# A change to a kernel

A Trainium2 kernel in raw Bass. Each change is traced through the code before it is run; then its result is given, and at the end why.

## The inputs

From the reference program:

~~~python
kernel_name = 'mk_gnn_resnorm_d1_gnn_r8_a3c55a'
~~~

The reference program's inputs, by name, type and shape:

~~~text
x: float32 [12500, 128]
src: int32 [400000]
dst: int32 [400000]
edge_attr_4: float32 [400000, 4]
L0_gnn_agg_W: float32 [128, 128]
L0_gnn_agg_b: float32 [128]
L0_gnn_edge_W1: float32 [4, 128]
L0_gnn_edge_b1: float32 [128]
L0_gnn_edge_W2: float32 [128, 1]
L0_gnn_edge_b2: float32 [1]
L0_gnn_upd_W1: float32 [256, 128]
L0_gnn_upd_b1: float32 [128]
L0_gnn_upd_W2: float32 [128, 128]
L0_gnn_upd_b2: float32 [128]
L0_gnn_ln_g: float32 [128]
L0_gnn_ln_b: float32 [128]
L0_gnn_res_W: float32 [128, 128]
~~~

## The kernel

This version passes the check below. Parts that the changes do not touch are left out, as marked.

~~~python
from contextlib import ExitStack
import concourse.bass as bass
from concourse import mybir
def gnn_layer(nc, x, src, dst, edge_attr, agg_w, agg_b, edge_w1, edge_b1, edge_w2, edge_b2,
              upd_w1, upd_b1, upd_w2, upd_b2, ln_g, ln_b, res_w, out):
    F32 = mybir.dt.float32
    BF16 = mybir.dt.bfloat16
    I32 = mybir.dt.int32
    ALU = mybir.AluOpType
    ACT = mybir.ActivationFunctionType
    AX = mybir.AxisListType
    P = 128
    N, D = x.shape
    E, A = edge_attr.shape
    J = 25
    C = E // (P * J)
    W = -(-N // P)
    TAIL = N - (W - 1) * P
    GW = 4
    G = W // GW
    GL = W - G * GW
    S = 5
    T = J // S
    Q = [0, 1, 2, 0, 1, 0]
    KB = T * len(Q) * A
    BANKS = [[g + T * b for b in range(GW)] for g in range(T)] + [[20, 21, 22, 23], [24]]
    HG = len(BANKS)
    DC = D + 1
    EPS = 1e-5
    assert C * P * J == E and C % 2 == 1 and G % 2 == 0 and GL == 2 and J % S == 0
    assert S == GW + 1 and J == sum(map(len, BANKS)) and KB <= P
    z_dram = nc.dram_tensor("z_nodes", [N, D], F32).ap()
    src_c = src.rearrange("(c p j) -> c p j", p=P, j=J)
    dst_c = dst.rearrange("(c p j) -> c p j", p=P, j=J)
    dst_rows = dst.rearrange("(c e) -> c e", e=P * J)
    attr_c = edge_attr.rearrange("(c p j) a -> c p (j a)", p=P, j=J)
    def group_rows(t, i):
        return t[bass.ds(i * (GW * P), GW * P), :].rearrange("(w p) f -> p w f", p=P)
    ctx = ExitStack()
    with ctx:
        def sb(name, shape, dt=F32):
            return ctx.enter_context(nc.sbuf_tensor(name, shape, dt))
        def sem(name):
            return ctx.enter_context(nc.semaphore(name))
        ident = sb("ident", [P, P])
        ident_b = sb("ident_b", [P, P], BF16)
        iota_i = sb("iota_i", [P, P], I32)
        iota_f = sb("iota_f", [P, P])
        base_i = sb("base_i", [P, W], I32)
        base_f = sb("base_f", [P, W])
# ... lines 51 to 61 left out
        w_e2 = sb("w_e2", [P, 1])
# ... lines 63 to 71 left out
        x_in = [sb(f"x_in{p}", [P, GW, D]) for p in range(2)]
        yT = [sb(f"yT{p}", [P, GW * P]) for p in range(2)]
        z_sb = [sb(f"z_sb{p}", [P, GW, D]) for p in range(2)]
        dst_tab = sb("dst_tab", [C, P * J], I32)
        mm_f = sb("mm_f", [C, 2])
        mm_i = sb("mm_i", [C, 2], I32)
        mm_w = sb("mm_w", [C, 2], I32)
        span_f = sb("span_f", [C, 2])
        span_i = sb("span_i", [1, C, 2], I32)
        src_sb = [sb(f"src_sb{p}", [P, J], I32) for p in range(2)]
        dst_sb = [sb(f"dst_sb{p}", [P, J], I32) for p in range(2)]
        attr_sb = [sb(f"attr_sb{p}", [P, J, A]) for p in range(2)]
        attr_r = [sb(f"attr_r{k}", [P, J, A]) for k in range(2)]
        attr_q = [sb(f"attr_q{p}", [P, J, len(Q), A], BF16) for p in range(2)]
        attrT = sb("attrT", [KB, S * P], BF16)
        e_h = [sb(f"e_h{p}", [P, GW * P]) for p in range(2)]
        tanh_e = sb("tanh_e", [P, J])
        e_w = [sb(f"e_w{p}", [P, J]) for p in range(2)]
        dst_f = sb("dst_f", [P, J])
        dst_loc = sb("dst_loc", [P, J])
        ring = sb("ring", [P, J, D])
        msg = [sb(f"msg{p}", [P, J, DC]) for p in range(2)]
        onehot = sb("onehot", [P, J, P])
        acc = sb("acc", [P, W + 1, DC])
        cnt = sb("cnt", [P, W])
        rcnt = sb("rcnt", [P, W])
        agg_n = [msg[p][:, 0:GW, 0:D] for p in range(2)]
        xb = [msg[p][:, GW:2 * GW, 0:D] for p in range(2)]
        ctr = [msg[p][:, 2 * GW:3 * GW, 0:D] for p in range(2)]
        fin = [msg[p][:, 3 * GW:4 * GW, 0:D] for p in range(2)]
        hT = e_h
        res = z_sb
        stats = [[sb(f"stats{k}{p}", [P, GW, 6]) for p in range(2)] for k in range(2)]
        mv = [[sb(f"mv{k}{p}", [P, GW, 2]) for p in range(2)] for k in range(2)]
# ... lines 106 to 108 left out
        banks = [ctx.enter_context(nc.psum_tensor(f"banks{b}", [P, 1024], F32)) for b in range(4)]
        bank = [banks[b // 2][:, (b % 2) * 512:(b % 2) * 512 + 512] for b in range(8)]
        psXT, psA, psZ = bank[0:2], bank[2:4], bank[4:6]
        psAttr, psEw, psHid, psAgg, psTab = bank[0].bitcast(BF16), bank[1], bank[2:4], banks[2], bank[6]
        psU, psH, psN = bank[0:2], bank[2:4], bank[4:6]
        first_in = sem("first_in")
        w_in = sem("w_in")
# ... lines 116 to 119 left out
        pool_const = sem("pool_const")
# ... lines 121 to 129 left out
        z_ready = sem("z_ready")
        z_out = [sem(f"z_out{p}") for p in range(2)]
        tab_step = sem("tab_step")
        span_f_ready = sem("span_f_ready")
        span_mm = sem("span_mm")
        span_ready = sem("span_ready")
        src_in = [sem(f"src_in{p}") for p in range(2)]
        dst_in = [sem(f"dst_in{p}") for p in range(2)]
        attr_in = [sem(f"attr_in{p}") for p in range(2)]
        attr_step = sem("attr_step")
        attr_ready = sem("attr_ready")
# ... lines 141 to 143 left out
        e_h_ready = sem("e_h_ready")
        ew_mm = sem("ew_mm")
        tanh_ready = sem("tanh_ready")
        e_w_ready = sem("e_w_ready")
        dst_f_ready = sem("dst_f_ready")
        gathered = [sem(f"gathered{s}") for s in range(S)]
        scaled = sem("scaled")
        loc_ready = sem("loc_ready")
        onehot_ready = sem("onehot_ready")
        onehot_used = sem("onehot_used")
        chunk_used = sem("chunk_used")
        acc_added = sem("acc_added")
        rcnt_ready = sem("rcnt_ready")
# ... lines 157 to 173 left out
        FIRST_IN = 16 * 3
        WEIGHTS_IN = 16 * 9
        BEFORE_LAST = 16 * (G // 2)
        LO = G * GW * P
        def small(i, least=2):
            return isinstance(i, int) and i < least
        def over_groups(eng, stages):
            lag = max(k for _, k in stages)
            first = lag + 2 + lag % 2
            for t in range(first):
                for f, k in stages:
                    if t >= k:
                        f(t - k, (t - k) % 2)
            with eng.Fori(first, G - 1, 2) as t:
                for odd in range(2):
                    for f, k in stages:
                        f(t + (odd - k), (odd - k) % 2)
            for t in range(G, G + 1 + lag):
                for f, k in stages:
                    if t - k <= G:
                        f(t - k, (t - k) % 2, *([True] if t - k == G else []))
        block = ctx.enter_context(nc.Block())
        @block.sync
        def _(sp):
            def load_x(i, p, last=False):
                if last:
                    sp.wait_ge(tail_zero, 1)
                    sp.dma_start(x_in[p][:, 0, :], x[LO:LO + P, :]).then_inc(x_ready[p], 16)
                    sp.dma_start(x_in[p][0:TAIL, 1, :], x[LO + P:N, :]).then_inc(x_ready[p], 16)
                    return
                if not small(i):
                    sp.wait_ge(xT_mm, i - 1)
                sp.dma_start(x_in[p][:, :, :], group_rows(x, i)).then_inc(x_ready[p], 16)
            def load_attr(c, p):
                if not small(c):
                    sp.wait_ge(attr_ready, c - 1)
                sp.dma_start(attr_sb[p][:, :, :].rearrange("p j a -> p (j a)"),
                             attr_c[bass.ds(c, 1), :, :].rearrange("o p j -> (o p) j")).then_inc(attr_in[p], 16)
            sp.dma_start(w_agg[:, :], agg_w).then_inc(first_in, 16)
            load_x(0, 0)
            load_x(1, 1)
            load_attr(0, 0)
            load_attr(1, 1)
            for i in range(2, 4):
                load_x(i, i % 2)
            R = C // 8 * 8
            sp.dma_start(dst_tab[0:R, :], dst_rows[0:R, :]).then_inc(tab_in, 16)
            sp.dma_start(dst_tab[R:C, :], dst_rows[R:C, :]).then_inc(tab_in, 16)
            with sp.Fori(4, G - 1, 2) as g:
                load_x(g, 0)
                load_x(g + 1, 1)
            load_x(G, 0, last=True)
            def load_src(c, p):
                if not small(c):
                    sp.wait_ge(scaled, S * (c - 1))
                sp.dma_start(src_sb[p][:, :],
                             src_c[bass.ds(c, 1), :, :].rearrange("o p j -> (o p) j")).then_inc(src_in[p], 16)
            def load_dst(c, p):
                if not small(c):
                    sp.wait_ge(dst_f_ready, c - 1)
                sp.dma_start(dst_sb[p][:, :],
                             dst_c[bass.ds(c, 1), :, :].rearrange("o p j -> (o p) j")).then_inc(dst_in[p], 16)
            for p in range(2):
                load_src(p, p)
                load_dst(p, p)
            load_attr(2, 0)
            load_attr(3, 1)
            with sp.Fori(2, C - 4, 2) as c:
                for p in range(2):
                    load_attr(c + (2 + p), p)
                    load_src(c + p, p)
                    load_dst(c + p, p)
            load_attr(C - 1, 0)
            for c in range(C - 3, C):
                load_src(c, c % 2)
                load_dst(c, c % 2)
            def load_xo(i, p, last=False):
                if not small(i):
                    sp.wait_ge(xb_ready, i - 1)
                if last:
                    sp.dma_start(x_in[p][:, 0, :], x[LO:LO + P, :]).then_inc(xo_in[p], 16)
                    sp.dma_start(x_in[p][0:TAIL, 1, :], x[LO + P:N, :]).then_inc(xo_in[p], 16)
                else:
                    sp.dma_start(x_in[p][:, :, :], group_rows(x, i)).then_inc(xo_in[p], 16)
# ... lines 258 to 269 left out
        def _(pool):
            nc.gpsimd.memset(ident[:, :], 0.0).then_inc(pool_const, 1)
            pool.wait_ge(pool_const, 1)
            nc.gpsimd.affine_select(out=ident[:, :], in_=ident[:, :], compare_op=ALU.not_equal, fill=1.0, base=0,
                                    pattern=[[-1, P]], channel_multiplier=1).then_inc(pool_const, 1)
            nc.gpsimd.iota(iota_i[:, :], [[1, P]], base=0, channel_multiplier=0).then_inc(pool_const, 1)
            nc.gpsimd.iota(base_i[:, :], [[P, W]], base=0, channel_multiplier=0).then_inc(pool_const, 1)
            nc.gpsimd.memset(minus_half[:, :], -0.5).then_inc(pool_const, 1)
            for p in range(2):
                nc.gpsimd.memset(msg[p][:, :, D:DC], 1.0).then_inc(pool_const, 1)
            nc.gpsimd.memset(acc[:, :, :], 0.0).then_inc(pool_const, 1)
            pool.wait_ge(z_out[0], BEFORE_LAST + 32)
            pool.wait_ge(z_out[1], BEFORE_LAST)
            count = pool.alloc_register("segments_read")
            pool.reg_mov(count, 0)
            def gather_chunk(c, p):
                pool.wait_ge(src_in[p], 8 * (c - p) + 16)
                for s in range(S):
                    if not small(c, 1):
                        pool.reg_add(count, count, 1)
                        pool.wait_ge(pool_const, 5)
                        pool.wait_ge(scaled, count)
                    for j in range(s * T, s * T + T):
                        nc.gpsimd.indirect_dma_start(
                            out=ring[:, j, :], out_offset=None, in_=z_dram[:, :],
                            in_offset=bass.IndirectOffsetOnAxis(ap=src_sb[p][:, j:j + 1], axis=0),
                        ).then_inc(gathered[s], 16)
            gather_chunk(0, 0)
            gather_chunk(1, 1)
            with pool.Fori(2, C - 2, 2) as c:
                gather_chunk(c, 0)
                gather_chunk(c + 1, 1)
            gather_chunk(C - 1, 0)
            def shift_x(i, p, last=False):
                nw = GL if last else GW
                pool.wait_ge(xo_in[p], (BEFORE_LAST + 32) if last else 8 * (i - p) + 16)
                if not small(i):
                    pool.wait_ge(r_ready, i - 1)
                nc.gpsimd.tensor_tensor(xb[p][:, 0:nw, :], x_in[p][:, 0:nw, :],
                                        b_row[:, :].unsqueeze(1).to_broadcast([P, nw, D]),
                                        ALU.add).then_inc(xb_ready, 1)
            def inv_std(k):
                def stage(i, p, last=False):
                    nw = GL if last else GW
                    pool.wait_ge(var_ready[k], i + 1)
                    if k == 1 and not small(i):
                        pool.wait_ge(res_ready, i - 1)
                    nc.gpsimd.tensor_tensor(rstd[k][p][:, 0:nw], var_e[k][p][:, 0:nw], minus_half[:, 0:nw],
                                            ALU.pow).then_inc(rstd_ready[k], 1)
                return stage
            pool.wait_ge(rcnt_ready, 2)
            over_groups(pool, [(inv_std(0), 1), (inv_std(1), 2), (shift_x, 0)])
        @block.scalar
        def _(act):
# ... lines 324 to 359 left out
            def edge_step(c, p):
                later = not small(c, 1)
                act.wait_ge(attr_mm, c + 1)
                if later:
                    act.wait_ge(hid_mm, HG * c)
                nc.scalar.copy(attrT[:, :], psAttr[0:KB, 0:S * P]).then_inc(attrT_ready, 1)
                for g in range(HG):
                    n = len(BANKS[g]) * P
                    act.wait_ge(hid_mm, HG * c + g + 1)
                    if g >= 2:
                        act.wait_ge(ew_mm, HG * c + g - 1)
                    elif later:
                        act.wait_ge(ew_mm, HG * c)
                    nc.scalar.activation(e_h[g % 2][:, 0:n], psHid[g % 2][:, 0:n], ACT.Silu,
                                         bias=b_e1[:, :]).then_inc(e_h_ready, 1)
                act.wait_ge(ew_mm, HG * c + HG)
                nc.scalar.activation(tanh_e[:, :], psEw[:, 0:J], ACT.Tanh, bias=b_e2h[:, :],
                                     scale=0.5).then_inc(tanh_ready, 1)
                act.wait_ge(tanh_ready, c + 1)
                nc.scalar.activation(e_w[p][:, :], tanh_e[:, :], ACT.Copy, bias=0.5, scale=0.5).then_inc(e_w_ready, 1)
            def scale_step(c, p):
                act.wait_ge(e_w_ready, c + 1)
                if not small(c):
                    act.wait_ge(chunk_used, c - 1)
                for s in range(S):
                    act.wait_ge(gathered[s], (c + 1) * (16 * T))
                    for j in range(s * T, s * T + T):
                        ins = nc.scalar.activation(msg[p][:, j, 0:D], ring[:, j, :], ACT.Copy,
                                                   scale=e_w[p][:, j:j + 1])
                    ins.then_inc(scaled, 1)
            edge_step(0, 0)
            edge_step(1, 1)
# ... lines 392 to 435 left out
        def _(pe):
# ... lines 437 to 464 left out
            def edge_net(c, p):
                later = not small(c, 1)
                pe.wait_ge(attr_ready, c + 1)
                if later:
                    pe.wait_ge(attrT_ready, c)
                for b in range(S):
                    mm = nc.tensor.transpose(psAttr[0:KB, b * P:b * P + P],
                                             attr_q[p][:, b * T:b * T + T, :, :].rearrange("p t q a -> p (t q a)"),
                                             ident_b[:, :])
                mm.then_inc(attr_mm, 1)
                pe.wait_ge(attrT_ready, c + 1)
                if later:
                    pe.wait_ge(e_h_ready, HG * c)
                def hidden(g):
                    to = psHid[g % 2]
                    if g < T:
                        mm = nc.tensor.matmul(to[:, 0:GW * P], w_e1b[:, g, :], attrT[:, 0:GW * P],
                                              start=True, stop=True)
                    else:
                        for n, j in enumerate(BANKS[g]):
                            mm = nc.tensor.matmul(to[:, n * P:n * P + P], w_e1b[:, j % T, :],
                                                  attrT[:, (j // T) * P:(j // T) * P + P], start=True, stop=True)
                    mm.then_inc(hid_mm, 1)
                hidden(0)
                hidden(1)
                if later:
                    pe.wait_ge(tanh_ready, c)
                for g in range(HG):
                    pe.wait_ge(e_h_ready, HG * c + g + 1)
                    for n, j in enumerate(BANKS[g]):
                        mm = nc.tensor.matmul(psEw[:, j:j + 1], e_h[g % 2][:, n * P:n * P + P],
                                              w_e2[:, :], start=True, stop=True)
                    mm.then_inc(ew_mm, 1)
                    if g + 2 < HG:
                        hidden(g + 2)
            visit = pe.alloc_register("pe_visit")
            pe.reg_mov(visit, 0)
            win = [pe.alloc_register("pe_win_lo"), pe.alloc_register("pe_win_hi")]
            def aggregate(c, p):
                pe.wait_ge(scaled, S * c + S)
                pe.load(win, span_i[0:1, bass.ds(c, 1), :])
                lo = pe.snap(win[0], min_val=0, max_val=W - 1)
                hi = pe.snap(win[1], min_val=1, max_val=W)
                with pe.Fori(lo, hi, 1) as w:
                    v = pe.snap(visit, min_val=0, max_val=W * C)
                    pe.wait_ge(acc_added, v + 1)
                    for s in range(S):
                        pe.wait_ge(onehot_ready, v * S + s + 1)
                        for j in range(s * T, s * T + T):
                            mm = nc.tensor.matmul(psAgg[:, bass.ds((v % 2) * 512, DC)], onehot[:, j, :],
                                                  msg[p][:, j, :], start=(j == 0), stop=(j == J - 1))
                        mm.then_inc(onehot_used, 1)
                    pe.reg_add(visit, visit, 1)
                pe.wait_ge(onehot_used, pe.snap(visit, min_val=0, max_val=W * C) * S + S)
                pe.sem_inc(chunk_used, 1)
            edge_net(0, 0)
            edge_net(1, 1)
            pe.wait_ge(span_f_ready, 2)
            for k in range(2):
                mm = nc.tensor.matmul(psTab[0:1, k * P:k * P + C], span_f[:, k:k + 1], ident[0:C, 0:C],
                                      start=True, stop=True)
            mm.then_inc(span_mm, 1)
            pe.wait_ge(span_ready, 2)
            edge_net(2, 0)
            aggregate(0, 0)
            edge_net(3, 1)
            aggregate(1, 1)
            with pe.Fori(3, C - 3, 2) as c:
                edge_net(c + 1, 0)
                aggregate(c - 1, 0)
                edge_net(c + 2, 1)
                aggregate(c, 1)
            edge_net(C - 1, 0)
            aggregate(C - 3, 0)
            aggregate(C - 2, 1)
            aggregate(C - 1, 0)
            def update1(i, p, last=False):
                nw = GL if last else GW
                pe.wait_ge(agg_ready, i + 1)
                if not small(i):
                    pe.wait_ge(u_ready, i - 1)
                nc.tensor.matmul(psU[p][:, 0:nw * P], w_u1x[:, :], xT[:, bass.ds(i * (GW * P), nw * P)],
                                 start=True, stop=False)
                for w in range(nw):
                    mm = nc.tensor.matmul(psU[p][:, w * P:w * P + P], agg_n[p][:, w, :], ident[:, :],
                                          start=False, stop=(w == nw - 1))
                mm.then_inc(u_mm, 1)
# ... lines 552 to 560 left out
            def transpose_h(i, p, last=False):
                pe.wait_ge(hT_ready, i + 1)
                if not small(i):
                    pe.wait_ge(ctr_ready, i - 1)
                for w in range(GL if last else GW):
                    mm = nc.tensor.transpose(psN[p][:, w * P:w * P + P], hT[p][:, w * P:w * P + P], ident[:, :])
                mm.then_inc(n_mm, 1)
            over_groups(pe, [(update1, 0), (update2, 1), (transpose_h, 2)])
        @block.vector
        def _(dve):
            nc.vector.memset(w_e1b[:, :, :], 0.0).then_inc(w_e1_split, 1)
            dve.wait_ge(w_e1_in, 32)
            nc.vector.tensor_copy(w_e1p[0][:, :], w_e1[:, :]).then_inc(tab_step, 1)
            dve.wait_ge(tab_step, 1)
            nc.vector.tensor_tensor(w_e1r[0][:, :], w_e1[:, :], w_e1p[0][:, :], ALU.subtract).then_inc(w_e1_split, 1)
            dve.wait_ge(w_e1_split, 2)
            nc.vector.tensor_copy(w_e1p[1][:, :], w_e1r[0][:, :]).then_inc(w_e1_split, 1)
# ... lines 578 to 581 left out
            nc.vector.tensor_copy(w_e1p[2][:, :], w_e1r[1][:, :]).then_inc(w_e1_split, 1)
            dve.wait_ge(pool_const, 4)
            nc.vector.tensor_copy(ident_b[:, :], ident[:, :]).then_inc(dve_const, 1)
            nc.vector.tensor_copy(iota_f[:, :], iota_i[:, :]).then_inc(dve_const, 1)
            nc.vector.tensor_copy(base_f[:, :], base_i[:, :]).then_inc(dve_const, 1)
            nc.vector.tensor_scalar(b_e2h[:, :], b_e2[:, :], 0.5, None, ALU.mult).then_inc(dve_const, 1)
            def split_attr(c, p):
                a, q = attr_sb[p], attr_q[p]
                def copies(k):
                    return [P, J, k, A]
                dve.wait_ge(attr_in[p], 8 * (c - p) + 16)
                if not small(c):
                    dve.wait_ge(attr_mm, c - 1)
                nc.vector.tensor_copy(q[:, :, 0:3, :], a[:, :, :].unsqueeze(2).to_broadcast(copies(3))).then_inc(attr_step, 1)
                dve.wait_ge(attr_step, c * 4 + 1)
                nc.vector.tensor_tensor(attr_r[0][:, :, :], a[:, :, :], q[:, :, 0, :], ALU.subtract).then_inc(attr_step, 1)
                dve.wait_ge(attr_step, c * 4 + 2)
                nc.vector.tensor_copy(q[:, :, 3:5, :], attr_r[0][:, :, :].unsqueeze(2).to_broadcast(copies(2))).then_inc(attr_step, 1)
                dve.wait_ge(attr_step, c * 4 + 3)
                nc.vector.tensor_tensor(attr_r[1][:, :, :], attr_r[0][:, :, :], q[:, :, 3, :], ALU.subtract).then_inc(attr_step, 1)
                dve.wait_ge(attr_step, c * 4 + 4)
                nc.vector.tensor_copy(q[:, :, 5, :], attr_r[1][:, :, :]).then_inc(attr_ready, 1)
# ... lines 604 to 616 left out
                nc.vector.tensor_copy(z_sb[p][:, 0:nw, :].rearrange("p w f -> p (w f)"),
                                      psZ[p][:, 0:nw * P]).then_inc(z_ready, 1)
            over_groups(dve, [(evacuate_xT, 0), (evacuate_z, 2)])
            dve.wait_ge(tab_in, 32)
            nc.vector.tensor_reduce(mm_f[:, 0:1], dst_tab[:, :], AX.X, ALU.min).then_inc(tab_step, 1)
            nc.vector.tensor_reduce(mm_f[:, 1:2], dst_tab[:, :], AX.X, ALU.max).then_inc(tab_step, 1)
            dve.wait_ge(tab_step, 3)
            nc.vector.tensor_copy(mm_i[:, :], mm_f[:, :]).then_inc(tab_step, 1)
            dve.wait_ge(tab_step, 4)
            nc.vector.tensor_scalar(mm_w[:, :], mm_i[:, :], P.bit_length() - 1, None,
                                    ALU.arith_shift_right).then_inc(tab_step, 1)
            dve.wait_ge(tab_step, 5)
            nc.vector.tensor_copy(span_f[:, 0:1], mm_w[:, 0:1]).then_inc(span_f_ready, 1)
            nc.vector.tensor_scalar(span_f[:, 1:2], mm_w[:, 1:2], 1, None, ALU.add).then_inc(span_f_ready, 1)
            nc.vector.memset(psAgg[:, 512:512 + DC], 0.0).then_inc(dve_const, 1)
            dve.wait_ge(span_mm, 1)
            for k in range(2):
                nc.vector.tensor_copy(span_i[0:1, :, k], psTab[0:1, k * P:k * P + C]).then_inc(span_ready, 1)
            dve.wait_ge(dve_const, 5)
            dve.wait_ge(pool_const, 8)
            dve.sem_inc(onehot_used, S)
            dve.sem_inc(acc_added, 1)
            visit = dve.alloc_register("dve_visit")
            dve.reg_mov(visit, 0)
            before = dve.alloc_register("dve_window_before")
            dve.reg_mov(before, W)
            win = [dve.alloc_register("dve_win_lo"), dve.alloc_register("dve_win_hi")]
            def add_before(v, own=False):
                window = dve.snap(before, min_val=0, max_val=W)
                to = acc[:, bass.ds(window, 1), :].rearrange("p o f -> p (o f)")
                dve.wait_ge(onehot_used, v * S + S)
                dve.wait_ge(acc_added, v + 1)
                if own:
                    dve.wait_ge(onehot_ready, v * S + S)
                nc.vector.tensor_tensor(to, to, psAgg[:, bass.ds(((v + 1) % 2) * 512, DC)],
                                        ALU.add).then_inc(acc_added, 1)
            def visit_windows(c, p):
                dve.wait_ge(dst_in[p], 8 * (c - p) + 16)
                nc.vector.tensor_copy(dst_f[:, :], dst_sb[p][:, :]).then_inc(dst_f_ready, 1)
                dve.wait_ge(dst_f_ready, c + 1)
                dve.load(win, span_i[0:1, bass.ds(c, 1), :])
                lo = dve.snap(win[0], min_val=0, max_val=W - 1)
                hi = dve.snap(win[1], min_val=1, max_val=W)
                with dve.Fori(lo, hi, 1) as w:
                    v = dve.snap(visit, min_val=0, max_val=W * C)
                    nc.vector.tensor_scalar(dst_loc[:, :], dst_f[:, :], base_f[:, bass.ds(w, 1)], None,
                                            ALU.subtract).then_inc(loc_ready, 1)
                    dve.wait_ge(loc_ready, v + 1)
                    for s in range(S):
                        t = slice(s * T, s * T + T)
                        dve.wait_ge(onehot_used, v * S + s + 1)
                        nc.vector.tensor_tensor(onehot[:, t, :], iota_f[:, :].unsqueeze(1).to_broadcast([P, T, P]),
                                                dst_loc[:, t].unsqueeze(2).to_broadcast([P, T, P]),
                                                ALU.is_equal).then_inc(onehot_ready, 1)
                    add_before(v, own=True)
                    dve.reg_mov(before, w)
                    dve.reg_add(visit, visit, 1)
            split_attr(2, 0)
            split_attr(3, 1)
            dve.wait_ge(span_ready, 2)
            visit_windows(0, 0)
            with dve.Fori(1, C - 5, 2) as c:
                split_attr(c + 3, 0)
                visit_windows(c, 1)
                split_attr(c + 4, 1)
                visit_windows(c + 1, 0)
            split_attr(C - 1, 0)
            for c in range(C - 4, C):
                visit_windows(c, c % 2)
            v = dve.snap(visit, min_val=0, max_val=W * C)
            add_before(v)
            dve.wait_ge(acc_added, v + 2)
            nc.vector.tensor_scalar(cnt[:, :], acc[:, 0:W, D], 1.0, None, ALU.max).then_inc(rcnt_ready, 1)
            dve.wait_ge(rcnt_ready, 1)
            nc.vector.reciprocal(rcnt[:, :], cnt[:, :]).then_inc(rcnt_ready, 1)
            def windows(last):
                return range(GL if last else GW)
# ... lines 694 to 710 left out
            def aggregate_stats(k, p, last):
                for w in windows(last):
                    ins = nc.vector.bn_aggr(mv[k][p][:, w, :], stats[k][p][:, w, :])
                ins.then_inc(mv_ready[k], 1)
# ... lines 715 to 771 left out
_INS = ['x', 'src', 'dst', 'edge_attr_4', 'L0_gnn_agg_W', 'L0_gnn_agg_b', 'L0_gnn_edge_W1', 'L0_gnn_edge_b1',
        'L0_gnn_edge_W2', 'L0_gnn_edge_b2', 'L0_gnn_upd_W1', 'L0_gnn_upd_b1', 'L0_gnn_upd_W2', 'L0_gnn_upd_b2',
        'L0_gnn_ln_g', 'L0_gnn_ln_b', 'L0_gnn_res_W']
def kernel(**inputs):
# ... lines 776 to 781 left out
    for name in _INS:
        a = _np.ascontiguousarray(inputs[name])
        arrays[f"in_{name}_dram"] = a
        args.append(nc.dram_tensor(f"in_{name}_dram", a.shape, _mybir.dt.from_np(a.dtype), kind="ExternalInput").ap())
    shape = _np.shape(inputs["x"])
    args.append(nc.dram_tensor("out_dram", shape, _mybir.dt.float32, kind="ExternalOutput").ap())
# ... lines 788 to 791 left out
~~~

## The check

Each version is built for the chip and then run in the instruction-level simulator with its race detector on. The run must end, and the outputs must be finite and agree with the reference within bounds. A version can fail by a data race, a semaphore race, a deadlock, NaN or inf, wrong values, a read of memory that it has not written, or a refusal by the build. The simulator fills memory that was never written with NaN and refuses most reads of bytes that still belong to an earlier tile.

## Change 1, to the kernel above

~~~diff
--- before.py
+++ after.py
@@ -30,8 +30,8 @@
     assert C * P * J == E and C % 2 == 1 and G % 2 == 0 and GL == 2 and J % S == 0
     assert S == GW + 1 and J == sum(map(len, BANKS)) and KB <= P
     z_dram = nc.dram_tensor("z_nodes", [N, D], F32).ap()
-    src_c = src.rearrange("(c p j) -> c p j", p=P, j=J)
-    dst_c = dst.rearrange("(c p j) -> c p j", p=P, j=J)
+    src_c = src.rearrange("(c j p) -> c j p", p=P, j=J)
+    dst_c = dst.rearrange("(c j p) -> c j p", p=P, j=J)
     dst_rows = dst.rearrange("(c e) -> c e", e=P * J)
     attr_c = edge_attr.rearrange("(c p j) a -> c p (j a)", p=P, j=J)
     def group_rows(t, i):
@@ -72,34 +72,34 @@
         x_in = [sb(f"x_in{p}", [P, GW, D]) for p in range(2)]
         yT = [sb(f"yT{p}", [P, GW * P]) for p in range(2)]
         z_sb = [sb(f"z_sb{p}", [P, GW, D]) for p in range(2)]
-        dst_tab = sb("dst_tab", [C, P * J], I32)
-        mm_f = sb("mm_f", [C, 2])
-        mm_i = sb("mm_i", [C, 2], I32)
-        mm_w = sb("mm_w", [C, 2], I32)
-        span_f = sb("span_f", [C, 2])
-        span_i = sb("span_i", [1, C, 2], I32)
+        mm_f = sb("mm_f", [C, S, 2])
+        mm_i = sb("mm_i", [C, S, 2], I32)
+        mm_w = sb("mm_w", [C, S, 2], I32)
+        span_i = sb("span_i", [1, C, S * 2], I32)
+        idx_rows = [sb(f"idx_rows{p}", [2 * J, P], I32) for p in range(2)]
+        idx_f = sb("idx_f", [2 * J, P])
         src_sb = [sb(f"src_sb{p}", [P, J], I32) for p in range(2)]
-        dst_sb = [sb(f"dst_sb{p}", [P, J], I32) for p in range(2)]
         attr_sb = [sb(f"attr_sb{p}", [P, J, A]) for p in range(2)]
         attr_r = [sb(f"attr_r{k}", [P, J, A]) for k in range(2)]
         attr_q = [sb(f"attr_q{p}", [P, J, len(Q), A], BF16) for p in range(2)]
         attrT = sb("attrT", [KB, S * P], BF16)
-        e_h = [sb(f"e_h{p}", [P, GW * P]) for p in range(2)]
+        e_h = sb("e_h", [P, J * P])
         tanh_e = sb("tanh_e", [P, J])
         e_w = [sb(f"e_w{p}", [P, J]) for p in range(2)]
-        dst_f = sb("dst_f", [P, J])
-        dst_loc = sb("dst_loc", [P, J])
+        dst_f = [sb(f"dst_f{p}", [P, J]) for p in range(2)]
         ring = sb("ring", [P, J, D])
-        msg = [sb(f"msg{p}", [P, J, DC]) for p in range(2)]
+        msg = sb("msg", [P, J, DC])
         onehot = sb("onehot", [P, J, P])
+        dst_tab = onehot.bitcast(I32)[0:C, :, :].rearrange("c j p -> c (j p)")
         acc = sb("acc", [P, W + 1, DC])
         cnt = sb("cnt", [P, W])
         rcnt = sb("rcnt", [P, W])
-        agg_n = [msg[p][:, 0:GW, 0:D] for p in range(2)]
-        xb = [msg[p][:, GW:2 * GW, 0:D] for p in range(2)]
-        ctr = [msg[p][:, 2 * GW:3 * GW, 0:D] for p in range(2)]
-        fin = [msg[p][:, 3 * GW:4 * GW, 0:D] for p in range(2)]
-        hT = e_h
+        free = [msg, ring]
+        agg_n = [free[p][:, 0:GW, 0:D] for p in range(2)]
+        xb = [free[p][:, GW:2 * GW, 0:D] for p in range(2)]
+        ctr = [free[p][:, 2 * GW:3 * GW, 0:D] for p in range(2)]
+        fin = [free[p][:, 3 * GW:4 * GW, 0:D] for p in range(2)]
+        hT = [e_h[:, p * GW * P:(p + 1) * GW * P] for p in range(2)]
         res = z_sb
         stats = [[sb(f"stats{k}{p}", [P, GW, 6]) for p in range(2)] for k in range(2)]
         mv = [[sb(f"mv{k}{p}", [P, GW, 2]) for p in range(2)] for k in range(2)]
@@ -109,7 +109,7 @@
         banks = [ctx.enter_context(nc.psum_tensor(f"banks{b}", [P, 1024], F32)) for b in range(4)]
         bank = [banks[b // 2][:, (b % 2) * 512:(b % 2) * 512 + 512] for b in range(8)]
         psXT, psA, psZ = bank[0:2], bank[2:4], bank[4:6]
-        psAttr, psEw, psHid, psAgg, psTab = bank[0].bitcast(BF16), bank[1], bank[2:4], banks[2], bank[6]
+        psAttr, psEw, psHid, psAgg, psIdx = bank[0].bitcast(BF16), bank[1], bank[2:4], banks[2], bank[6]
         psU, psH, psN = bank[0:2], bank[2:4], bank[4:6]
         first_in = sem("first_in")
         w_in = sem("w_in")
@@ -130,11 +130,13 @@
         z_ready = sem("z_ready")
         z_out = [sem(f"z_out{p}") for p in range(2)]
         tab_step = sem("tab_step")
-        span_f_ready = sem("span_f_ready")
-        span_mm = sem("span_mm")
-        span_ready = sem("span_ready")
-        src_in = [sem(f"src_in{p}") for p in range(2)]
-        dst_in = [sem(f"dst_in{p}") for p in range(2)]
+        windows_ready = sem("windows_ready")
+        span_in = sem("span_in")
+        idx_in = [sem(f"idx_in{p}") for p in range(2)]
+        idx_f_ready = sem("idx_f_ready")
+        idx_mm = sem("idx_mm")
+        src_ready = sem("src_ready")
+        dst_ready = sem("dst_ready")
         attr_in = [sem(f"attr_in{p}") for p in range(2)]
         attr_step = sem("attr_step")
         attr_ready = sem("attr_ready")
@@ -145,12 +147,10 @@
         ew_mm = sem("ew_mm")
         tanh_ready = sem("tanh_ready")
         e_w_ready = sem("e_w_ready")
-        dst_f_ready = sem("dst_f_ready")
         gathered = [sem(f"gathered{s}") for s in range(S)]
         scaled = sem("scaled")
-        loc_ready = sem("loc_ready")
         onehot_ready = sem("onehot_ready")
-        onehot_used = sem("onehot_used")
+        sums_ready = sem("sums_ready")
         chunk_used = sem("chunk_used")
         acc_added = sem("acc_added")
         rcnt_ready = sem("rcnt_ready")
@@ -209,6 +209,12 @@
                     sp.wait_ge(attr_ready, c - 1)
                 sp.dma_start(attr_sb[p][:, :, :].rearrange("p j a -> p (j a)"),
                              attr_c[bass.ds(c, 1), :, :].rearrange("o p j -> (o p) j")).then_inc(attr_in[p], 16)
+            def load_idx(c, p):
+                if not small(c):
+                    sp.wait_ge(idx_f_ready, c - 1)
+                for k, rows in enumerate((src_c, dst_c)):
+                    sp.dma_start(idx_rows[p][k * J:k * J + J, :],
+                                 rows[bass.ds(c, 1), :, :].rearrange("o j p -> (o j) p")).then_inc(idx_in[p], 16)
             sp.dma_start(w_agg[:, :], agg_w).then_inc(first_in, 16)
             load_x(0, 0)
             load_x(1, 1)
@@ -216,6 +222,8 @@
             load_attr(1, 1)
             for i in range(2, 4):
                 load_x(i, i % 2)
+            load_idx(0, 0)
+            load_idx(1, 1)
             R = C // 8 * 8
             sp.dma_start(dst_tab[0:R, :], dst_rows[0:R, :]).then_inc(tab_in, 16)
             sp.dma_start(dst_tab[R:C, :], dst_rows[R:C, :]).then_inc(tab_in, 16)
@@ -223,30 +231,18 @@
                 load_x(g, 0)
                 load_x(g + 1, 1)
             load_x(G, 0, last=True)
-            def load_src(c, p):
-                if not small(c):
-                    sp.wait_ge(scaled, S * (c - 1))
-                sp.dma_start(src_sb[p][:, :],
-                             src_c[bass.ds(c, 1), :, :].rearrange("o p j -> (o p) j")).then_inc(src_in[p], 16)
-            def load_dst(c, p):
-                if not small(c):
-                    sp.wait_ge(dst_f_ready, c - 1)
-                sp.dma_start(dst_sb[p][:, :],
-                             dst_c[bass.ds(c, 1), :, :].rearrange("o p j -> (o p) j")).then_inc(dst_in[p], 16)
-            for p in range(2):
-                load_src(p, p)
-                load_dst(p, p)
+            sp.wait_ge(windows_ready, 2)
+            sp.dma_start(span_i[:, :, :], mm_w[:, :, :].rearrange("c s k -> c (s k)")).then_inc(span_in, 16)
             load_attr(2, 0)
             load_attr(3, 1)
-            with sp.Fori(2, C - 4, 2) as c:
+            load_idx(2, 0)
+            load_idx(3, 1)
+            with sp.Fori(4, C - 2, 2) as c:
                 for p in range(2):
-                    load_attr(c + (2 + p), p)
-                    load_src(c + p, p)
-                    load_dst(c + p, p)
+                    load_attr(c + p, p)
+                    load_idx(c + p, p)
             load_attr(C - 1, 0)
-            for c in range(C - 3, C):
-                load_src(c, c % 2)
-                load_dst(c, c % 2)
+            load_idx(C - 1, 0)
             def load_xo(i, p, last=False):
                 if not small(i):
                     sp.wait_ge(xb_ready, i - 1)
@@ -275,15 +271,14 @@
             nc.gpsimd.iota(iota_i[:, :], [[1, P]], base=0, channel_multiplier=0).then_inc(pool_const, 1)
             nc.gpsimd.iota(base_i[:, :], [[P, W]], base=0, channel_multiplier=0).then_inc(pool_const, 1)
             nc.gpsimd.memset(minus_half[:, :], -0.5).then_inc(pool_const, 1)
-            for p in range(2):
-                nc.gpsimd.memset(msg[p][:, :, D:DC], 1.0).then_inc(pool_const, 1)
+            nc.gpsimd.memset(msg[:, :, D:DC], 1.0).then_inc(pool_const, 1)
             nc.gpsimd.memset(acc[:, :, :], 0.0).then_inc(pool_const, 1)
             pool.wait_ge(z_out[0], BEFORE_LAST + 32)
             pool.wait_ge(z_out[1], BEFORE_LAST)
             count = pool.alloc_register("segments_read")
             pool.reg_mov(count, 0)
             def gather_chunk(c, p):
-                pool.wait_ge(src_in[p], 8 * (c - p) + 16)
+                pool.wait_ge(src_ready, c + 1)
                 for s in range(S):
                     if not small(c, 1):
                         pool.reg_add(count, count, 1)
@@ -366,25 +361,23 @@
                 for g in range(HG):
                     n = len(BANKS[g]) * P
                     act.wait_ge(hid_mm, HG * c + g + 1)
-                    if g >= 2:
-                        act.wait_ge(ew_mm, HG * c + g - 1)
-                    elif later:
-                        act.wait_ge(ew_mm, HG * c)
-                    nc.scalar.activation(e_h[g % 2][:, 0:n], psHid[g % 2][:, 0:n], ACT.Silu,
+                    first, step = BANKS[g][0], T if g < T else 1
+                    to = e_h[:, :].rearrange("f (p j) -> f j p", j=J)[:, first:BANKS[g][-1] + 1:step, :]
+                    nc.scalar.activation(to, psHid[g % 2][:, 0:n].rearrange("f (j p) -> f j p", p=P), ACT.Silu,
                                          bias=b_e1[:, :]).then_inc(e_h_ready, 1)
-                act.wait_ge(ew_mm, HG * c + HG)
+                act.wait_ge(ew_mm, c + 1)
                 nc.scalar.activation(tanh_e[:, :], psEw[:, 0:J], ACT.Tanh, bias=b_e2h[:, :],
                                      scale=0.5).then_inc(tanh_ready, 1)
                 act.wait_ge(tanh_ready, c + 1)
                 nc.scalar.activation(e_w[p][:, :], tanh_e[:, :], ACT.Copy, bias=0.5, scale=0.5).then_inc(e_w_ready, 1)
             def scale_step(c, p):
                 act.wait_ge(e_w_ready, c + 1)
-                if not small(c):
-                    act.wait_ge(chunk_used, c - 1)
+                if not small(c, 1):
+                    act.wait_ge(chunk_used, c)
                 for s in range(S):
                     act.wait_ge(gathered[s], (c + 1) * (16 * T))
                     for j in range(s * T, s * T + T):
-                        ins = nc.scalar.activation(msg[p][:, j, 0:D], ring[:, j, :], ACT.Copy,
+                        ins = nc.scalar.activation(msg[:, j, 0:D], ring[:, j, :], ACT.Copy,
                                                    scale=e_w[p][:, j:j + 1])
                     ins.then_inc(scaled, 1)
             edge_step(0, 0)
@@ -489,53 +482,53 @@
                 hidden(1)
                 if later:
                     pe.wait_ge(tanh_ready, c)
-                for g in range(HG):
-                    pe.wait_ge(e_h_ready, HG * c + g + 1)
-                    for n, j in enumerate(BANKS[g]):
-                        mm = nc.tensor.matmul(psEw[:, j:j + 1], e_h[g % 2][:, n * P:n * P + P],
-                                              w_e2[:, :], start=True, stop=True)
-                    mm.then_inc(ew_mm, 1)
-                    if g + 2 < HG:
-                        hidden(g + 2)
+                for g in range(2, HG):
+                    pe.wait_ge(e_h_ready, HG * c + g - 1)
+                    hidden(g)
+                pe.wait_ge(e_h_ready, HG * c + HG)
+                for j in range(J):
+                    mm = nc.tensor.matmul(psEw[:, j:j + 1], e_h[:, j * P:j * P + P], w_e2[:, :], start=True, stop=True)
+                mm.then_inc(ew_mm, 1)
+            def transpose_idx(c, p):
+                pe.wait_ge(idx_f_ready, c + 1)
+                if not small(c, 1):
+                    pe.wait_ge(dst_ready, c)
+                nc.tensor.transpose(psIdx[:, 0:2 * J], idx_f[:, :], ident[0:2 * J, 0:2 * J]).then_inc(idx_mm, 1)
             visit = pe.alloc_register("pe_visit")
             pe.reg_mov(visit, 0)
-            win = [pe.alloc_register("pe_win_lo"), pe.alloc_register("pe_win_hi")]
+            win = [pe.alloc_register(f"pe_win{n}") for n in range(2 * S)]
             def aggregate(c, p):
-                pe.wait_ge(scaled, S * c + S)
                 pe.load(win, span_i[0:1, bass.ds(c, 1), :])
-                lo = pe.snap(win[0], min_val=0, max_val=W - 1)
-                hi = pe.snap(win[1], min_val=1, max_val=W)
-                with pe.Fori(lo, hi, 1) as w:
-                    v = pe.snap(visit, min_val=0, max_val=W * C)
-                    pe.wait_ge(acc_added, v + 1)
-                    for s in range(S):
-                        pe.wait_ge(onehot_ready, v * S + s + 1)
+                for s in range(S):
+                    pe.wait_ge(scaled, S * c + s + 1)
+                    lo = pe.snap(win[2 * s], min_val=0, max_val=W - 1)
+                    hi = pe.snap(win[2 * s + 1], min_val=1, max_val=W)
+                    with pe.Fori(lo, hi, 1):
+                        v = pe.snap(visit, min_val=0, max_val=W * C * S)
+                        pe.wait_ge(acc_added, v + 1)
+                        pe.wait_ge(onehot_ready, v + 1)
                         for j in range(s * T, s * T + T):
                             mm = nc.tensor.matmul(psAgg[:, bass.ds((v % 2) * 512, DC)], onehot[:, j, :],
-                                                  msg[p][:, j, :], start=(j == 0), stop=(j == J - 1))
-                        mm.then_inc(onehot_used, 1)
-                    pe.reg_add(visit, visit, 1)
-                pe.wait_ge(onehot_used, pe.snap(visit, min_val=0, max_val=W * C) * S + S)
+                                                  msg[:, j, :], start=(j == s * T), stop=(j == s * T + T - 1))
+                        mm.then_inc(sums_ready, 1)
+                        pe.reg_add(visit, visit, 1)
+                pe.wait_ge(sums_ready, pe.snap(visit, min_val=0, max_val=W * C * S) + 1)
                 pe.sem_inc(chunk_used, 1)
+            transpose_idx(0, 0)
+            transpose_idx(1, 1)
             edge_net(0, 0)
             edge_net(1, 1)
-            pe.wait_ge(span_f_ready, 2)
-            for k in range(2):
-                mm = nc.tensor.matmul(psTab[0:1, k * P:k * P + C], span_f[:, k:k + 1], ident[0:C, 0:C],
-                                      start=True, stop=True)
-            mm.then_inc(span_mm, 1)
-            pe.wait_ge(span_ready, 2)
-            edge_net(2, 0)
+            pe.wait_ge(span_in, 16)
+            transpose_idx(2, 0)
             aggregate(0, 0)
-            edge_net(3, 1)
-            aggregate(1, 1)
-            with pe.Fori(3, C - 3, 2) as c:
+            with pe.Fori(1, C - 4, 2) as c:
+                transpose_idx(c + 2, 1)
                 edge_net(c + 1, 0)
-                aggregate(c - 1, 0)
+                aggregate(c, 1)
+                transpose_idx(c + 3, 0)
                 edge_net(c + 2, 1)
-                aggregate(c, 1)
+                aggregate(c + 1, 0)
             edge_net(C - 1, 0)
-            aggregate(C - 3, 0)
             aggregate(C - 2, 1)
             aggregate(C - 1, 0)
             def update1(i, p, last=False):
@@ -585,6 +578,8 @@
             nc.vector.tensor_copy(iota_f[:, :], iota_i[:, :]).then_inc(dve_const, 1)
             nc.vector.tensor_copy(base_f[:, :], base_i[:, :]).then_inc(dve_const, 1)
             nc.vector.tensor_scalar(b_e2h[:, :], b_e2[:, :], 0.5, None, ALU.mult).then_inc(dve_const, 1)
+            visit = dve.alloc_register("dve_visit")
+            dve.reg_mov(visit, 0)
             def split_attr(c, p):
                 a, q = attr_sb[p], attr_q[p]
                 def copies(k):
@@ -617,73 +612,87 @@
                 nc.vector.tensor_copy(z_sb[p][:, 0:nw, :].rearrange("p w f -> p (w f)"),
                                       psZ[p][:, 0:nw * P]).then_inc(z_ready, 1)
             over_groups(dve, [(evacuate_xT, 0), (evacuate_z, 2)])
+            def convert_idx(c, p):
+                dve.wait_ge(idx_in[p], 16 * (c - p) + 32)
+                if not small(c, 1):
+                    dve.wait_ge(idx_mm, c)
+                nc.vector.tensor_copy(idx_f[:, :], idx_rows[p][:, :]).then_inc(idx_f_ready, 1)
+            def take_idx(c, p):
+                dve.wait_ge(idx_mm, c + 1)
+                if not small(c):
+                    dve.wait_ge(scaled, S * (c - 1))
+                nc.vector.tensor_copy(src_sb[p][:, :], psIdx[:, 0:J]).then_inc(src_ready, 1)
+                if not small(c):
+                    dve.wait_ge(onehot_ready, dve.snap(visit, min_val=0, max_val=W * C * S))
+                nc.vector.tensor_copy(dst_f[p][:, :], psIdx[:, J:2 * J]).then_inc(dst_ready, 1)
+            convert_idx(0, 0)
+            take_idx(0, 0)
+            convert_idx(1, 1)
+            take_idx(1, 1)
+            convert_idx(2, 0)
             dve.wait_ge(tab_in, 32)
-            nc.vector.tensor_reduce(mm_f[:, 0:1], dst_tab[:, :], AX.X, ALU.min).then_inc(tab_step, 1)
-            nc.vector.tensor_reduce(mm_f[:, 1:2], dst_tab[:, :], AX.X, ALU.max).then_inc(tab_step, 1)
+            segments = dst_tab.rearrange("c (s e) -> c s e", s=S)
+            nc.vector.tensor_reduce(mm_f[:, :, 0], segments, AX.X, ALU.min).then_inc(tab_step, 1)
+            nc.vector.tensor_reduce(mm_f[:, :, 1], segments, AX.X, ALU.max).then_inc(tab_step, 1)
             dve.wait_ge(tab_step, 3)
-            nc.vector.tensor_copy(mm_i[:, :], mm_f[:, :]).then_inc(tab_step, 1)
+            nc.vector.tensor_copy(mm_i[:, :, :], mm_f[:, :, :]).then_inc(tab_step, 1)
             dve.wait_ge(tab_step, 4)
-            nc.vector.tensor_scalar(mm_w[:, :], mm_i[:, :], P.bit_length() - 1, None,
-                                    ALU.arith_shift_right).then_inc(tab_step, 1)
-            dve.wait_ge(tab_step, 5)
-            nc.vector.tensor_copy(span_f[:, 0:1], mm_w[:, 0:1]).then_inc(span_f_ready, 1)
-            nc.vector.tensor_scalar(span_f[:, 1:2], mm_w[:, 1:2], 1, None, ALU.add).then_inc(span_f_ready, 1)
+            nc.vector.tensor_scalar(mm_w[:, :, :], mm_i[:, :, :], P.bit_length() - 1, None,
+                                    ALU.arith_shift_right).then_inc(windows_ready, 1)
+            dve.wait_ge(windows_ready, 1)
+            nc.vector.tensor_scalar(mm_w[:, :, 1], mm_w[:, :, 1], 1, None, ALU.add).then_inc(windows_ready, 1)
             nc.vector.memset(psAgg[:, 512:512 + DC], 0.0).then_inc(dve_const, 1)
-            dve.wait_ge(span_mm, 1)
-            for k in range(2):
-                nc.vector.tensor_copy(span_i[0:1, :, k], psTab[0:1, k * P:k * P + C]).then_inc(span_ready, 1)
             dve.wait_ge(dve_const, 5)
-            dve.wait_ge(pool_const, 8)
-            dve.sem_inc(onehot_used, S)
+            dve.wait_ge(pool_const, 7)
+            dve.sem_inc(sums_ready, 1)
             dve.sem_inc(acc_added, 1)
-            visit = dve.alloc_register("dve_visit")
-            dve.reg_mov(visit, 0)
             before = dve.alloc_register("dve_window_before")
             dve.reg_mov(before, W)
-            win = [dve.alloc_register("dve_win_lo"), dve.alloc_register("dve_win_hi")]
-            def add_before(v, own=False):
+            win = [dve.alloc_register(f"dve_win{n}") for n in range(2 * S)]
+            seg_free = [dve.alloc_register(f"dve_segment_free{s}") for s in range(S)]
+            for s in range(S):
+                dve.reg_mov(seg_free[s], 1)
+            def add_before(v):
                 window = dve.snap(before, min_val=0, max_val=W)
                 to = acc[:, bass.ds(window, 1), :].rearrange("p o f -> p (o f)")
-                dve.wait_ge(onehot_used, v * S + S)
+                dve.wait_ge(sums_ready, v + 1)
                 dve.wait_ge(acc_added, v + 1)
-                if own:
-                    dve.wait_ge(onehot_ready, v * S + S)
                 nc.vector.tensor_tensor(to, to, psAgg[:, bass.ds(((v + 1) % 2) * 512, DC)],
                                         ALU.add).then_inc(acc_added, 1)
             def visit_windows(c, p):
-                dve.wait_ge(dst_in[p], 8 * (c - p) + 16)
-                nc.vector.tensor_copy(dst_f[:, :], dst_sb[p][:, :]).then_inc(dst_f_ready, 1)
-                dve.wait_ge(dst_f_ready, c + 1)
                 dve.load(win, span_i[0:1, bass.ds(c, 1), :])
-                lo = dve.snap(win[0], min_val=0, max_val=W - 1)
-                hi = dve.snap(win[1], min_val=1, max_val=W)
-                with dve.Fori(lo, hi, 1) as w:
-                    v = dve.snap(visit, min_val=0, max_val=W * C)
-                    nc.vector.tensor_scalar(dst_loc[:, :], dst_f[:, :], base_f[:, bass.ds(w, 1)], None,
-                                            ALU.subtract).then_inc(loc_ready, 1)
-                    dve.wait_ge(loc_ready, v + 1)
-                    for s in range(S):
-                        t = slice(s * T, s * T + T)
-                        dve.wait_ge(onehot_used, v * S + s + 1)
-                        nc.vector.tensor_tensor(onehot[:, t, :], iota_f[:, :].unsqueeze(1).to_broadcast([P, T, P]),
-                                                dst_loc[:, t].unsqueeze(2).to_broadcast([P, T, P]),
-                                                ALU.is_equal).then_inc(onehot_ready, 1)
-                    add_before(v, own=True)
-                    dve.reg_mov(before, w)
-                    dve.reg_add(visit, visit, 1)
+                dve.wait_ge(dst_ready, c + 1)
+                for s in range(S):
+                    lo = dve.snap(win[2 * s], min_val=0, max_val=W - 1)
+                    hi = dve.snap(win[2 * s + 1], min_val=1, max_val=W)
+                    t = slice(s * T, s * T + T)
+                    with dve.Fori(lo, hi, 1) as w:
+                        v = dve.snap(visit, min_val=0, max_val=W * C * S)
+                        dve.wait_ge(sums_ready, dve.snap(seg_free[s], min_val=1, max_val=W * C * S + 1))
+                        nc.vector.scalar_tensor_tensor(
+                            onehot[:, t, :], iota_f[:, :].unsqueeze(1).to_broadcast([P, T, P]),
+                            base_f[:, bass.ds(w, 1)], dst_f[p][:, t].unsqueeze(2).to_broadcast([P, T, P]),
+                            ALU.add, ALU.is_equal).then_inc(onehot_ready, 1)
+                        add_before(v)
+                        dve.reg_mov(before, w)
+                        dve.reg_add(visit, visit, 1)
+                        dve.reg_add(seg_free[s], visit, 1)
             split_attr(2, 0)
-            split_attr(3, 1)
-            dve.wait_ge(span_ready, 2)
+            dve.wait_ge(span_in, 16)
             visit_windows(0, 0)
-            with dve.Fori(1, C - 5, 2) as c:
+            with dve.Fori(1, C - 4, 2) as c:
+                take_idx(c + 1, 0)
+                convert_idx(c + 2, 1)
+                split_attr(c + 2, 1)
+                visit_windows(c, 1)
+                take_idx(c + 2, 1)
+                convert_idx(c + 3, 0)
                 split_attr(c + 3, 0)
-                visit_windows(c, 1)
-                split_attr(c + 4, 1)
                 visit_windows(c + 1, 0)
-            split_attr(C - 1, 0)
-            for c in range(C - 4, C):
-                visit_windows(c, c % 2)
-            v = dve.snap(visit, min_val=0, max_val=W * C)
+            take_idx(C - 1, 0)
+            visit_windows(C - 2, 1)
+            visit_windows(C - 1, 0)
+            v = dve.snap(visit, min_val=0, max_val=W * C * S)
             add_before(v)
             dve.wait_ge(acc_added, v + 2)
             nc.vector.tensor_scalar(cnt[:, :], acc[:, 0:W, D], 1.0, None, ALU.max).then_inc(rcnt_ready, 1)
~~~

### Trace

1. The diff in order.
   - `src_c`, `dst_c` become `(c j p)`, so column j holds edges j*128 to j*128+127.
   - Buffers: `dst_tab` aliases `onehot`; `mm_f`, `mm_i`, `mm_w` become [C, 5, 2]; `span_i` becomes [1, C, 10]. `idx_rows[2]` and `idx_f` are new, `dst_f` is doubled, and `e_h` and `msg` become single. The late views use `msg` and `ring`.
   - PSUM: `psTab` becomes `psIdx`, still bank 6.
   - Semaphores: new `windows_ready`, `span_in`, `idx_in`, `idx_f_ready`, `idx_mm`, `src_ready`, `dst_ready`, `sums_ready`; the span, `dst_in`, `src_in`, `dst_f_ready`, `loc_ready` and `onehot_used` ones are gone.
   - SP: `load_idx`, a wait on `windows_ready`, a DMA into `span_i`, new loop bounds.
   - Pool: one memset fewer, wait on `src_ready`.
   - ScalarE: strided `e_h` writes, `ew_mm` counted per chunk, `chunk_used` c.
   - PE: 25 columns at once, `transpose_idx`, a window loop per segment, new chunk loop.
   - VectorE: `convert_idx`, `take_idx`, per-segment table, `seg_free`, new chunk loop.

2. Does the strided `e_h` still give the weight of the right edge? The write view `f (p j) -> f j p` puts attribute column j, partition p at p*25+j, which is the edge number in the chunk. PE reads `e_h[:, j*P:j*P + P]`, so `psEw[m, j]` belongs to edge j*128+m. `src_c` uses the same order. For g=1, `BANKS[1]` = [1, 6, 11, 16] and the slice is 1:17:5, four columns; g=5 gives 20:24:1, g=6 gives 24:25:1. The layout agrees.

3. The waits on `ew_mm` inside the g loop are gone. Can ScalarE overwrite `e_h` of chunk c-1 under PE's reads? `edge_step(c-1)` itself waits `act.wait_ge(ew_mm, c+1)` in its own c, i.e. ew_mm >= c for chunk c-1, and that increment sits on the last of the 25 matmuls. Matmuls complete in program order by the Trainium skill's TensorEngine page, so the whole buffer has been read. `hidden(g)` for g=2 waits e_h_ready >= 7c+1, the activation of g=0, which frees `psHid[0]`; g=6 waits 7c+5, the activation of g=4. No overlap there.

4. `dst_tab` on `onehot`: bytes per partition 25*128*4 = 12800 and 3200*4 = 12800. The first `onehot` write follows `dve.wait_ge(tab_step, 3)`, which covers both reductions (1 from the weight split, 2 and 3 from them). No write lands under a read. Space shrinks: a separate 12800-byte table and one `msg` go, one larger `e_h` comes.

5. `psIdx`: [50, 128] transposed to [128, 50] in bank 6. `transpose_idx(1)` waits dst_ready >= 1, so `take_idx(0)` has read both halves. `convert_idx(1)` waits idx_mm >= 1 before overwriting `idx_f`. Ordered.

6. `idx_in` counts: each `load_idx` adds 2*16 = 32 to its parity. `convert_idx(c, p)` waits 16*(c-p)+32: c=0 needs idx_in[0] >= 32, c=1 needs idx_in[1] >= 32, c=2 needs idx_in[0] >= 64. The numbers match the loads. The remaining question is when `load_idx(2, 0)` is issued.

7. The SP stream after the x loads: `load_idx(0, 0)`, `load_idx(1, 1)`, the two `dst_tab` DMAs, the x loop, `load_x(G, 0, last=True)`, then
   `sp.wait_ge(windows_ready, 2)`, the `span_i` DMA, `load_attr(2, 0)`, `load_attr(3, 1)`, and only then `load_idx(2, 0)`.
   Before that wait idx_in[0] can hold 32 and no more.

8. The VectorE stream after `over_groups`: `convert_idx(0, 0)`, `take_idx(0, 0)`, `convert_idx(1, 1)`, `take_idx(1, 1)`, `convert_idx(2, 0)`, `dve.wait_ge(tab_in, 32)`, the reductions, then the two increments of `windows_ready`.
   - convert 0: idx_in[0] = 32, passes; idx_f_ready = 1.
   - PE transposes, idx_mm = 1; take 0 sets src_ready and dst_ready to 1.
   - convert 1: idx_in[1] = 32, idx_mm = 1, passes. PE waits dst_ready >= 1 and transposes, idx_mm = 2; take 1 passes.
   - convert 2: `dve.wait_ge(idx_in[p], 16 * (c - p) + 32)` is idx_in[0] >= 64, while the value is 32.
   
9. Does anything else raise idx_in[0] or windows_ready? `idx_in` is incremented only in `load_idx` on SP. `windows_ready` is incremented only by the shift and the add on `mm_w`, both later in VectorE's own program than convert 2. Waits on one engine's stream are met in order, so the add cannot pass the blocked wait. SP holds at windows_ready >= 2 with value 0, VectorE holds at idx_in[0] >= 64 with value 32. This is a closed cycle on every schedule and for any input.

10. The chunk loops. `Fori(lo, hi, 1)` with hi = last window + 1 shows an exclusive end. On PE, `Fori(1, C - 4, 2)` with C odd, for example C = 15, runs c = 1, 3, 5, 7, 9. The last trip does `edge_net(10)`, `aggregate(9)`, `edge_net(11)`, `aggregate(10)`; afterwards come `edge_net(14)`, `aggregate(13)`, `aggregate(14)`. Chunks 12 and 13 have no `edge_net`, and 11 and 12 no `aggregate`. VectorE's loop skips the matching visits. `edge_net(14)` waits attr_ready >= 15 although VectorE's printed splits stop at chunk 12, so the end of the chunk phase would stall as well. It is met later than step 9.

11. Earlier build risks: the `span_i` DMA pairs [1, C, 10] with [C, 10], equal in elements but not in rank; the Trainium skill does not say whether the builder minds. `onehot.bitcast(I32)` is taken on the tensor rather than a slice; also unstated. `scalar_tensor_tensor` has two SBUF tensor inputs and a scalar, all starting at partition 0, which is legal. ScalarE's middle lines and the node stage are left out; neither could supply the missing increments in printed code, since `idx_in` is new and its users are all in the diff.

12. Weighing. The index and weight layouts and the buffer reuse before the stall hold. The first fault is the certain cycle of steps 7 to 9, between SP's wait on `windows_ready` and VectorE's early `convert_idx(2, 0)`; the short loops of step 10 would stall later. The forecast is a deadlock, with a build refusal of the rank mismatch as the small alternative.

Verdict before the run: it deadlocks (chance of passing: 2 in 100).

### Result

The version deadlocked.

~~~text
DeadlockException: Deadlock detected!
simulate(): machine quiescent with 5 timeline(s) still parked — deadlock:
  Core 0: SP waits for DVE, DVE waits for SP.
  The program has branches, so an instruction said to be still to come may never run.
  Core 0: SP is stuck at I-98 (DMACopy, kernel.py:235): windows_ready (Sem121) is 0 and must be >= 2. DVE I-3068 (TensorScalarPtr, kernel.py:640) would add 1, but comes 5 instructions after I-3060, where DVE is stuck; 1 more instruction would add to it.
  Core 0: DVE is stuck at I-3060 (EventSemaphore, just before kernel.py:619): idx_in0 (Sem123) is 32 and must be >= 64. SP I-104 (DMACopy, kernel.py:216) would add 16, but comes 3 instructions after I-98, where SP is stuck; 5 more instructions would add to it.
  Core 0: ACT is stuck at I-934 (EventSemaphore, just before kernel.py:360): attr_mm (Sem133) is 2 and must be >= 3. PE I-1916 (Matmult, kernel.py:464) would add 1, but comes 75 instructions after I-1727, where PE is stuck; 2 more instructions would add to it.
  Core 0: PL is stuck at I-421 (RegisterAlu, just before kernel.py:288): src_ready (Sem127) is 2 and must be >= 3. DVE I-3332 (TensorCopy, kernel.py:624) would add 1, but comes 87 instructions after I-3060, where DVE is stuck; 2 more instructions would add to it.
  Core 0: PE is stuck at I-1727 (EventSemaphore, just before kernel.py:496): span_in (Sem122) is 0 and must be >= 16. SP I-98 (DMACopy, kernel.py:235) would add 16, but SP is stuck at it.
~~~

## Trying a fix

Steps 7 to 9 found it: SP holds at `windows_ready` 0 of 2, DVE at `idx_in0` 32 of 64. `load_idx(2, 0)` must precede SP's wait. Step 10's loop ends leave chunks C-4 and C-3 unprocessed on both engines; both ends need `C - 2`.

~~~diff
--- before.py
+++ after.py
@@ -232,9 +232,9 @@
                 load_x(g + 1, 1)
             load_x(G, 0, last=True)
+            load_idx(2, 0)
             sp.wait_ge(windows_ready, 2)
             sp.dma_start(span_i[:, :, :], mm_w[:, :, :].rearrange("c s k -> c (s k)")).then_inc(span_in, 16)
             load_attr(2, 0)
             load_attr(3, 1)
-            load_idx(2, 0)
             load_idx(3, 1)
             with sp.Fori(4, C - 2, 2) as c:
@@ -522,5 +522,5 @@
             transpose_idx(2, 0)
             aggregate(0, 0)
-            with pe.Fori(1, C - 4, 2) as c:
+            with pe.Fori(1, C - 2, 2) as c:
                 transpose_idx(c + 2, 1)
                 edge_net(c + 1, 0)
@@ -681,5 +681,5 @@
             dve.wait_ge(span_in, 16)
             visit_windows(0, 0)
-            with dve.Fori(1, C - 4, 2) as c:
+            with dve.Fori(1, C - 2, 2) as c:
                 take_idx(c + 1, 0)
                 convert_idx(c + 2, 1)
~~~

The early load needs only `idx_f_ready` 1, which conversion 0 supplies, so `idx_in0` reaches 64 before the table work. With C odd the last loop trip is C-4: it transposes through C-1, runs `edge_net` through C-2 and aggregates through C-3, and the tail does the rest. SP's loop already matches. The risk lies in ScalarE's left-out chunk loop and node stage, whose order against the single `msg` and `e_h` cannot be read here. Chance of passing: 84 in 100.

The patched version passed the check.

The run confirms that `load_idx(2, 0)` ahead of SP's wait ends the cycle; the patched version was not run on a chip. It cures the fault and gives up nothing of the change. Moving the wait and the `span_i` DMA below `load_idx(3, 1)` would also do. The cause's "unprocessed on both engines" is inexact: PE skips `edge_net` for C-3 and C-2, and `aggregate` for C-4 and C-3. Nor is `C - 2` needed: an end of `C - 3` gives the same trips. No run tested the loop hunks alone.

## Why change 1 failed

The deciding rule comes from the code and the message: each engine stays at a wait until its semaphore reaches the value. The Trainium skill's page on hangs lists an unsatisfiable set of semaphore waits as a cause, so a chip would hang too (not run). The passing kernel before the change had no wait on `windows_ready` and no early conversion.

The trace in hindsight. The forecast was right, by the right cause. Steps 7 to 9 decided it. Step 10's second fault, the loops ending at `C - 4`, was never reached in the failing run. Recounted with C = 15 it holds: trips 1 to 9, no `edge_net` for chunks 12 and 13, no `aggregate` for 11 and 12. The patched version ends both loops at `C - 2`, which adds the trip at 11, so it lacks this fault. What the short loops alone would do is not run. The simulation started, which settles step 11's doubts: neither the `span_i` rank mismatch nor `onehot.bitcast(I32)` was refused. Step 11 noted left-out lines, but the cycle rests on printed ones.

To carry over. When a load is moved behind a new wait on its issuing queue, or its consumer is moved earlier on another engine, count the semaphore the consumer needs and list what the issuer must pass before posting it.
